# A change to a kernel

A Trainium2 kernel in raw Bass. Each change is traced through the code before it is run; then its result is given, and at the end why.

## The inputs

The reference program's inputs, by name, type and shape:

~~~text
x: float32 [32, 512, 512]
condB_dt: float32 [32]
itok_B_0_15: int32 [32]
L0_cond_A_grid: float32 [2, 512, 512]
L0_cond_B_grid: float32 [3, 512, 512]
L1_cond_down_W: float32 [128, 512]
L1_cond_down_b: float32 [128]
L1_cond_up_W: float32 [512, 128]
L1_cond_up_b: float32 [512]
L1_cond_expert_W: float32 [16, 128, 128]
L1_cond_expert_b: float32 [16, 128]
L1_cond_domain_emb: float32 [16, 128]
L1_cond_ln_gamma: float32 [512]
L1_cond_ln_beta: float32 [512]
~~~

## The kernel

This version passes the check below. Lines that stand in the diff are not repeated here, as marked.

~~~python
import concourse.bass as bass
from concourse import mybir
from contextlib import ExitStack
def stencil_adapter_kernel(nc, x, dt_b, expert_id, A_grid, B_grid, down_W, down_b, up_W, up_b,
                           expert_W, expert_b, domain_emb, ln_gamma, ln_beta, out):
    fp32, i32 = mybir.dt.float32, mybir.dt.int32
    ALU, ACT, AX = mybir.AluOpType, mybir.ActivationFunctionType, mybir.AxisListType
    NB, S, DD = x.shape
    A, E = down_b.shape[0], expert_b.shape[0]
    P = 128
# ... lines 11 to 16 stand in the diff
    V_UPB, V_DOWNB = ROWS, ROWS + CB
    GRAD = (3.0, -3.0, 1.0, 0.0)
    GRAD2 = (4.0, -6.0, 4.0, -1.0)
    EDGE = (-3.0, 4.0, -1.0)
    x_v = x.rearrange("b (p t) d -> b p (t d)", t=T)
    out_v = out.rearrange("b (p t) d -> b p (t d)", t=T)
    grid_v = [g.rearrange("c (p t) d -> c p t d", t=T) for g in (A_grid, B_grid)]
    comb_dram = nc.dram_tensor("comb_dram", [ROWS, P, DD + CB], fp32, kind="Internal").ap()
    ctx = ExitStack()
    with ctx:
        def sb(name, shape, dt=fp32):
            return ctx.enter_context(nc.sbuf_tensor(name, shape, dt))
        def pb(name, shape):
            return ctx.enter_context(nc.psum_tensor(name, shape, fp32))
        def sem(name):
            return ctx.enter_context(nc.semaphore(name))
        c_xp, c_xm, c_yp, c_ym, c_c, c_z = (sb(n, [P, T, DD]) for n in ("c_xp", "c_xm", "c_yp", "c_ym", "c_c", "c_z"))
        c_yghost = sb("c_yghost", [P, 2, T, 4])
# ... lines 35 to 41 stand in the diff
        vecT = sb("vecT", [P, P])
# ... lines 43 to 48 stand in the diff
        U, V, Yp, Ym, C = (sb(n, [P, 2, T, H]) for n in ("U", "V", "Yp", "Ym", "C"))
        Z = sb("Z", [P, T, DD])
        D = sb("D", [P, T, H])
        yg_part = sb("yg_part", [P, 2, T, 4])
        de_part = sb("de_part", [P, 2, T, 3])
        xT = sb("xT", [P, CB, S])
        xbT = sb("xbT", [P, CB, S])
        hT = sb("hT", [A, S])
        comb = sb("comb", [P, 2, DD + CB])
        total = sb("total", [P, 4, 2])
        neg_mean = sb("neg_mean", [P, 4, 2])
        squares = sb("squares", [P, 4, 2])
        spent = sb("spent", [P, 2, DD])
        var = sb("var", [P, 4, 2])
# ... lines 63 to 73 stand in the diff
        upN = U[:, 1, :, :].rearrange("p t h -> p (t h)")[:, 0:DD]
        vec_a = V[:, 0, 0, 0:P]
        vec_b = V[:, 1, 0, 0:P]
        expert = sb("expert", [A, 2, A])
# ... lines 78 to 91 stand in the diff
        comb_stored = [sem(f"comb_stored{k}") for k in range(2)]
        stored = [sem(f"stored{n}") for n in range(4)]
# ... lines 94 to 101 stand in the diff
            with eng.Fori(LEAD // 2, NB // 2 - 1) as i:
                body(i * 2, 0)
                body(i * 2 + 1, 1)
            body(NB - 2, 0), body(NB - 1, 1)
        def pair_of(b, k, h, back):
            q = b * 2 + (h - back)
            return (q, (2 * k + h - back) % 4) if known(q, 0) else None
# ... lines 109 to 127 stand in the diff
                sp.dma_start(expert[:, k, :], expert_W[i * 2 + k]).then_inc(expert_in[k], 16)
            def comb_stores(i, k):
                sp.wait_ge(s["comb_sb_ready"], i * 2 + (k + 1))
                sp.dma_start(comb_dram[i * 2 + k], comb[:, k, :]).then_inc(comb_stored[k], 16)
            for k in range(2):
                expert_loads(0, k)
            with sp.Fori(1, E // 2) as i:
                for k in range(2):
                    expert_loads(i, k)
                    comb_stores(i - 1, k)
            for k in range(2):
                comb_stores(E // 2 - 1, k)
            for k in range(2):
                comb_stores(E // 2, k)
            for k in range(2):
                sp.wait_ge(comb_stored[k], 16 * (E // 2 + 1))
            sp.wait_ge(s["rows_ready"], 1)
            def load_comb(b, k):
                e = sp.value_load(rows[0:1, bass.ds(b, 1)], min_val=0, max_val=ROWS - 1)
                sp.dma_start(comb[:, k, :], comb_dram[bass.ds(e, 1), :, :].rearrange("a p d -> p (a d)")).then_inc(comb_in[k], 16)
            load_comb(0, 0)
            def store_pair(q, slot):
                b2, th = q
                n = slot
                src = g[:, n, :, :].rearrange("p a d -> p (a d)")
                sp.dma_start(out_v[bass.ds(b2, 1), :, th * 2 * DD:(th + 1) * 2 * DD].rearrange("a p d -> p (a d)"),
                             src).then_inc(stored[n], 16)
            def body(b, k):
                last = isinstance(b, int) and b == NB - 1
                if not last:
                    if known(b):
# ... lines 159 to 164 stand in the diff
                    for back, th in ((3, 1), (2, 0)):
                        if known(b, back):
                            sp.wait_ge(s["out_ready"], (b - back) * 2 + (th + 1))
                            store_pair((b - back, th), (2 * (k - back) + th) % 4)
            all_batches(sp, body)
            for q in range(2 * NB - 5, 2 * NB):
                sp.wait_ge(s["out_ready"], q + 1)
                store_pair((q // 2, q % 2), q % 4)
            for n in range(4):
                sp.wait_ge(stored[n], 16 * (NB // 2))
        @block.gpsimd
        def _(pool):
            pool.memset(wide[:, :], 0.0).then_inc(s["seeded"], 1)
            for tile, value in ((minus_half, -0.5), (one_over_d, 1.0 / DD), (eps, EPS)):
                pool.memset(tile[:, :], value).then_inc(s["seeded"], 1)
# ... lines 180 to 201 stand in the diff
                pool.wait_ge(s["var_done"], q + 1)
                pool.tensor_tensor(out=var_eps[:, n, :], in0=var[:, n, :], in1=eps[:, :], op=ALU.add).then_inc(s["ve_done"], 1)
                pool.wait_ge(s["ve_done"], q + 1)
                pool.tensor_tensor(out=rstd[:, n, :], in0=var_eps[:, n, :], in1=minus_half[:, :], op=ALU.pow).then_inc(s["rstd_ready"], 1)
            def body(b, k):
                for h in range(2):
                    products(b, k, h)
            all_batches(pool, body)
            for q in range(2 * NB - 5, 2 * NB):
                inverse_deviation(q, q % 4)
        @block.scalar
# ... lines 213 to 219 stand in the diff
            act.wait_ge(s["zeroed"], 3)
            act.dma_start(vec_a[0:E, :], expert_b).then_inc(s["vecs_in"], 16)
            act.dma_start(vec_b[0:E, :], domain_emb).then_inc(s["vecs_in"], 16)
            act.dma_start(vec_b[KEEP0:KEEP0 + 1, :], domain_emb[0:1, :]).then_inc(s["vecs_in"], 16)
# ... lines 224 to 253 stand in the diff
                act.activation(comb[:, k, DD:DD + CB], biasT[:, :, bass.ds(i * 2 + k, 1)].rearrange("p c a -> p (c a)"), ACT.Copy)
                act.activation(comb[:, k, 0:DD], src, ACT.Copy).then_inc(s["comb_sb_ready"], 1)
            def comb_row(i, k):
                act.wait_ge(s["comb_ps_ready"], i * 2 + (k + 1))
                comb_out(i, k, y_ps[2 + k][:, :])
            for k in range(2):
                comb_row(0, k)
            with act.Fori(1, E // 2) as i:
                for k in range(2):
                    comb_row(i, k)
            for k in range(2):
                comb_out(E // 2, k, upT[:, :])
            def statistics(q, n):
                if known(q):
                    act.wait_ge(s["squares_done"], q * 2)
                for j in range(2):
                    act.wait_ge(s["y_ready"], q * 2 + (j + 1))
                    act.activation(spent[:, j, :], y_ps[2 * (n % 2) + j][:, :], ACT.Identity,
                                   accum_out=total[:, n, j:j + 1]).then_inc(s["total_done"], 1)
                act.wait_ge(s["total_done"], q * 2 + 2)
                act.activation(neg_mean[:, n, :], total[:, n, :], ACT.Copy, scale=-1.0 / DD).then_inc(s["mean_done"], 1)
                act.wait_ge(s["mean_done"], q + 1)
                for j in range(2):
                    act.activation(spent[:, j, :], y_ps[2 * (n % 2) + j][:, :], ACT.Square, bias=neg_mean[:, n, j:j + 1],
# ... lines 278 to 283 stand in the diff
                    act.wait_ge(s["h_ready"], b + 0)
                    act.wait_ge(s["xb_ready"], b * CB)
                for c in range(CB):
# ... lines 287 to 295 stand in the diff
                act.wait_ge(s["x_taken"], b * CB + CB)
# ... lines 297 to 308 stand in the diff
            pe.wait_ge(s["wide_ready"], 1)
            pe.wait_ge(s["down_in"], 16)
            for c in range(CB):
                last = pe.transpose(x_ps[0][:, c * P:c * P + P], downN[:, c * P:c * P + P], ident)
            last.then_inc(s["weights_t"], 1)
            pe.wait_ge(s["up_in"], 16)
            for c in range(CB):
# ... lines 316 to 322 stand in the diff
                last = pe.matmul(y_ps[0][:, c * P:c * P + ROWS], upT[:, c * P:c * P + P], vecT[:, 0:ROWS], start=True, stop=True)
            last.then_inc(s["bias_ps"], 1)
            def comb_row(i, k):
                pe.wait_ge(expert_in[k], i * 16 + 16)
                if known(i):
                    pe.wait_ge(s["comb_sb_ready"], i * 2 + (k - 1))
                pe.matmul(y_ps[2 + k][:, :], expert[:, k, :], upT[:, :], start=True, stop=True).then_inc(s["comb_ps_ready"], 1)
            for k in range(2):
                comb_row(0, k)
            with pe.Fori(1, E // 2) as i:
                for k in range(2):
                    comb_row(i, k)
            def stencil(b, k, h):
                if h == 0:
                    pe.wait_ge(f_in[k], batch_loads(b, k))
# ... lines 338 to 346 stand in the diff
                    for t in range(T):
                        add(f[:, k, t, cols], t, start=(t == 0))
                    for t in range(T):
                        add(C[:, h, t, loc], t)
                    for t in range(T):
                        add(Yp[:, h, t, loc], t)
                    for t in range(T):
                        add(Ym[:, h, t, loc], t)
                    for t in range(T):
                        add(U[:, h, t, loc], (t - 1) % T, shift_up if t == 0 else None)
                    for t in range(T):
# ... lines 358 to 364 stand in the diff
                for t in (2 * th, 2 * th + 1):
                    if t == 0:
                        pe.wait_ge(s["hid_ready"], b + 1)
                        pe.wait_ge(comb_in[k], batch_combs(b, k))
                        pe.wait_ge(s["xb_ready"], b * CB + CB)
                    if known(b):
                        pe.wait_ge(s["g_done"], (b - 1) * T + (t + 1))
                    pe.matmul(y_ps[t][:, :], hT[:, t * P:t * P + P], comb[:, k, 0:DD], start=True, stop=False, skip_group_check=True)
                    for c in range(CB):
# ... lines 374 to 392 stand in the diff
        @block.vector
        def _(dve):
            dve.memset(vec_a, 0.0).then_inc(s["zeroed"], 1)
# ... lines 396 to 407 stand in the diff
            dve.wait_ge(s["idx_step"], 3)
            dve.tensor_tensor(out=idx_w[:, 3, :], in0=idx_w[:, 0, :], in1=idx_w[:, 1, :], op=ALU.add).then_inc(s["idx_step"], 1)
            dve.wait_ge(s["idx_step"], 4)
# ... lines 411 to 417 stand in the diff
                    r = j if side == 0 else 3 - j
                    col = j if side == 0 else DD - 4 + j
                    sign = 1.0 if side == 0 else -1.0
                    w = c_yghost[:, side, :, j]
                    dve.tensor_scalar(w, c_yp[:, :, col], 0.5 * GRAD2[r], None, ALU.mult).then_inc(s["edge_ready"], 1)
                    n_edge += 1
                    if GRAD[r]:
                        dve.wait_ge(s["edge_ready"], n_edge)
# ... lines 426 to 463 stand in the diff
                                                  op0=ALU.mult, op1=ALU.mult))
                    step(dve.scalar_tensor_tensor(out=rb0[:, r, :], in0=rb0[:, r, :], scalar=w_grad2[:, r:r + 1], in1=rf[:, r, :],
# ... lines 466 to 478 stand in the diff
                    step(dve.tensor_scalar(e, z[:, col:col + 1], -sign * EDGE[0], None, ALU.mult))
                    settle()
                    for jj, wgt in ((j1, EDGE[1]), (j2, EDGE[2])):
# ... lines 482 to 488 stand in the diff
                dve.wait_ge(s["u_ready"], b + 1)
                if known(b):
                    dve.wait_ge(s["x_ready"], (b - 1) * CB + (2 * h + 2))
                z0, z1 = (0, H + 1) if h == 0 else (H + 1, DD)
                dve.tensor_tensor(out=Z[:, :, z0:z1], in0=u[:, k, :, z0:z1], in1=c_z[:, :, z0:z1], op=ALU.mult).then_inc(s["z_done"], 1)
# ... lines 494 to 500 stand in the diff
                else:
                    dve.tensor_tensor(out=D[:, :, 0:H - 1], in0=Z[:, :, H + 1:DD], in1=Z[:, :, H - 1:DD - 2], op=ALU.subtract).then_inc(s["d_done"], 1)
                dve.wait_ge(s["edge_parts"], n + 1)
# ... lines 504 to 515 stand in the diff
                for j in range(2):
                    dve.wait_ge(s["squares_done"], q * 2 + (j + 1))
                    dve.scalar_tensor_tensor(out=g[:, n, j, :], in0=y_ps[2 * (n % 2) + j][:, :], scalar=neg_mean[:, n, j:j + 1],
                                             in1=gamma[:, :], op0=ALU.add, op1=ALU.mult).then_inc(s["g_done"], 1)
            def finish(q, n):
                dve.wait_ge(s["rstd_ready"], q + 1)
                dve.wait_ge(s["g_done"], q * 2 + 2)
                for j in range(2):
                    last = dve.scalar_tensor_tensor(out=g[:, n, j, :], in0=g[:, n, j, :], scalar=rstd[:, n, j:j + 1], in1=beta[:, :],
                                                    op0=ALU.mult, op1=ALU.add)
                last.then_inc(s["out_ready"], 1)
            def norm_slot(b, k, h):
                for back, what in ((4, centre), (5, finish)):
                    q = pair_of(b, k, h, back)
                    if q:
                        what(*q)
            def body(b, k):
                for h in range(2):
                    row_terms(b, k, h)
                    if isinstance(b, int) and (b, h) == (0, 0):
                        row_ghosts()
                    norm_slot(b, k, h)
            dve.wait_ge(s["weights_t"], 2)
            all_batches(dve, body)
            for m in range(5):
                q = 2 * NB - 4 + m
                if q < 2 * NB:
                    centre(q, q % 4)
                finish(q - 1, (q - 1) % 4)
_INS = ['x', 'condB_dt', 'itok_B_0_15', 'L0_cond_A_grid', 'L0_cond_B_grid', 'L1_cond_down_W', 'L1_cond_down_b',
        'L1_cond_up_W', 'L1_cond_up_b', 'L1_cond_expert_W', 'L1_cond_expert_b', 'L1_cond_domain_emb',
        'L1_cond_ln_gamma', 'L1_cond_ln_beta']
def kernel(**inputs):
    import numpy as _np
    import concourse.bacc as _bacc
    from concourse import mybir as _mybir
    from concourse.bass_utils import run_bass_kernel_spmd as _run
    nc = _bacc.Bacc("TRN2", target_bir_lowering=False, num_devices=1)
    arrays, args = {}, []
    for name in _INS:
        a = _np.ascontiguousarray(inputs[name])
        arrays[f"in_{name}_dram"] = a
        args.append(nc.dram_tensor(f"in_{name}_dram", a.shape, _mybir.dt.from_np(a.dtype), kind="ExternalInput").ap())
    args.append(nc.dram_tensor("out_0_dram", inputs["x"].shape, _mybir.dt.float32, kind="ExternalOutput").ap())
    stencil_adapter_kernel(nc, *args)
    r = _run(nc, [arrays], core_ids=[0])
    return r.results[0]["out_0_dram"]
~~~

## The check

Each version is built for the chip and then run in the instruction-level simulator with its race detector on. The run must end, and the outputs must be finite and agree with the reference within bounds. A version can fail by a data race, a semaphore race, a deadlock, NaN or inf, wrong values, a read of memory that it has not written, or a refusal by the build. The simulator fills memory that was never written with NaN and refuses most reads of bytes that still belong to an earlier tile. The race detector takes semaphore waits and drains, with what follows from them, as order. Queue order serves between TensorE's matmuls and transposes, except in the row-tile case below; on another engine it does not order a compute instruction's write after an earlier compute instruction's read, whatever the distance. It also counts as data races, when nothing orders them, two engines on one PSUM bank and 32-partition quadrant, reads included; two matmuls from different row tiles of one tiling mode into one bank and quadrant; and two Pool instructions in which different Q7 cores both read or both write the same 16 partitions, the cores being counted from each operand's start partition. A wait on an engine's compute instruction covers its earlier compute instructions. Most reads of SBUF or PSUM bytes last written under another tensor's name are refused, padding included.

## Change 1, to the kernel above

~~~diff
--- before.py
+++ after.py
@@ -11,6 +11,7 @@
     T = S // P
     CB = DD // P
     H = DD // 2
+    EDGE_OPS = 20
     LEAD = 4
     EPS = 1e-5
     KEEP0, KEEPN, ROWS = E, E + 1, E + 2
@@ -35,7 +36,7 @@
         c_dedge = sb("c_dedge", [P, 2, T, 3])
         wide = sb("wide", [P, P + 4])
         ident, shift_up, shift_down = wide[:, 2:P + 2], wide[:, 3:P + 3], wide[:, 1:P + 1]
-        dts = sb("dts", [P, NB])
+        dts = sb("dts", [P, 2])
         gamma, beta = sb("gamma", [P, DD]), sb("beta", [P, DD])
         downT = sb("downT", [P, CB, A])
         upT = sb("upT", [A, DD])
@@ -43,6 +44,7 @@
         biasT = sb("biasT", [P, CB, ROWS])
         rows = sb("rows", [1, NB], i32)
         ghosts = sb("ghosts", [P, DD])
+        picks = sb("picks", [P, 2 * NB])
         minus_half, one_over_d, eps = (sb(n, [P, 2]) for n in ("minus_half", "one_over_d", "eps"))
         f = sb("f", [P, 2, T, DD])
         u = sb("u", [P, 2, T, DD])
@@ -63,11 +65,10 @@
         var_eps = sb("var_eps", [P, 4, 2])
         rstd = sb("rstd", [P, 4, 2])
         g = sb("g", [P, 4, 2, DD])
-        rf = sb("rf", [2 * NB, T, DD])
-        rb2 = sb("rb2", [2 * NB, T, DD])
-        ra0, rb0 = xT[0:2 * NB, :, :], xbT[0:2 * NB, :, :]
-        w_grad, w_grad2, w_z = (sb(n, [2 * NB, 4]) for n in ("w_grad", "w_grad2", "w_z"))
-        dt2 = sb("dt2", [2 * NB, 1])
+        rf, rb2 = (sb(n, [P, 2, DD]) for n in ("rf", "rb2"))
+        ra0, rb0 = xT[:, 0:2, :], xbT[:, 0:2, :]
+        w_grad, w_grad2, w_z = (sb(n, [P, 2]) for n in ("w_grad", "w_grad2", "w_z"))
+        dt2 = sb("dt2", [P, 1])
         halfX, halfY = g[:, 0:2, :, :], g[:, 2:4, :, :]
         flat = lambda v: v.rearrange("p a b d -> p (a b d)")
         downN = U[:, 0, :, :].rearrange("p t h -> p (t h)")[:, 0:DD]
@@ -78,14 +79,15 @@
         idx_i = sb("idx_i", [1, NB], i32)
         idx_w = sb("idx_w", [1, 4, NB])
         x_ps = [pb(f"x_ps{n}", [P, S]) for n in range(2)]
-        h_ps = pb("h_ps", [A, S])
+        u_ps = pb("u_ps", [P, T, H])
         y_ps = [pb(f"y_ps{n}", [P, DD]) for n in range(T)]
-        names = ("grid_in small_in border_in vecs_in zeroed seeded wide_ready down_in up_in "
-                 "half_ready coef_ready edge_ready weights_t weights_ready vec_sum vec_t vec_ready bias_ps bias_ready "
+        names = ("small_in border_in vecs_in zeroed seeded wide_ready down_in up_in "
+                 "half_ready sum_ready c_ready z_ready coef_ready edge_ready weights_t weights_ready vec_sum vec_t vec_ready bias_ps bias_ready "
                  "comb_ps_ready comb_sb_ready border_step ghosts_ready idx_step rows_ready "
-                 "u_ready z_done d_done xp_done edge_parts edges_done xm_done uv_done y_done "
+                 "picks_ready u_ready u_ps_ready z_done d_done xp_done edge_parts edges_done xm_done uv_done y_done "
                  "x_ready x_taken xb_ready h_ready hid_ready y_ready total_done mean_done squares_done g_done var_done ve_done rstd_ready out_ready")
         s = {n: sem(n) for n in names.split()}
+        grid_in = {n: sem(f"grid_in_{n}") for n in ("A0", "B0", "A1", "B1", "B2")}
         f_in = [sem(f"f_in{k}") for k in range(2)]
         comb_in = [sem(f"comb_in{k}") for k in range(2)]
         expert_in = [sem(f"expert_in{k}") for k in range(2)]
@@ -94,8 +96,9 @@
         def known(n, least=1):
             return not isinstance(n, int) or n >= least
         def batch_loads(b, k):
+            return (b - k) * 16 + 32
+        def batch_combs(b, k):
             return (b - k) * 8 + 16
-        batch_combs = batch_loads
         def all_batches(eng, body):
             for b in range(LEAD):
                 body(b, b % 2)
@@ -109,19 +112,24 @@
         block = ctx.enter_context(nc.Block())
         @block.sync
         def _(sp):
-            sp.dma_start(c_ym[:, :, :], grid_v[0][1]).then_inc(s["grid_in"], 16)
-            sp.dma_start(c_yp[:, :, :], grid_v[1][1]).then_inc(s["grid_in"], 16)
-            sp.dma_start(c_xp[:, :, :], grid_v[1][0]).then_inc(s["grid_in"], 16)
-            sp.dma_start(c_xm[:, :, :], grid_v[0][0]).then_inc(s["grid_in"], 16)
-            sp.dma_start(c_z[:, :, :], grid_v[1][2]).then_inc(s["grid_in"], 16)
+            sp.dma_start(c_xp[:, :, :], grid_v[1][0]).then_inc(grid_in["B0"], 16)
+            sp.dma_start(c_xm[:, :, :], grid_v[0][0]).then_inc(grid_in["A0"], 16)
+            sp.dma_start(c_yp[:, :, :], grid_v[1][1]).then_inc(grid_in["B1"], 16)
+            sp.dma_start(c_ym[:, :, :], grid_v[0][1]).then_inc(grid_in["A1"], 16)
             sp.dma_start(f[:, 0, :, :], x_v[0]).then_inc(f_in[0], 16)
+            sp.dma_start(dts[:, 0:1], dt_b[0:1].partition_broadcast(P)).then_inc(f_in[0], 16)
+            sp.dma_start(c_z[:, :, :], grid_v[1][2]).then_inc(grid_in["B2"], 16)
+            for m in range(2):
+                for side in range(2):
+                    r0 = 2 * m + (0, S - 4)[side]
+                    p0 = 2 * NB * m + NB * side
+                    p1 = p0 + NB
+                    sp.dma_start(rf[p0:p1, :, :], x[:, r0:r0 + 2, :]).then_inc(s["border_in"], 16)
+                    sp.dma_start(dt2[p0:p1, :], dt_b.rearrange("(b a) -> b a", a=1)).then_inc(s["border_in"], 16)
+                    for dst, src in ((ra0[p0:p1], A_grid[0]), (rb0[p0:p1], B_grid[0]), (rb2[p0:p1, :, :], B_grid[2])):
+                        sp.dma_start(dst, src[r0:r0 + 2, :].partition_broadcast(NB)).then_inc(s["border_in"], 16)
             sp.dma_start(f[:, 1, :, :], x_v[1]).then_inc(f_in[1], 16)
-            for side, r0 in ((0, 0), (1, S - 4)):
-                p0, p1 = side * NB, (side + 1) * NB
-                sp.dma_start(rf[p0:p1, :, :], x[:, r0:r0 + 4, :]).then_inc(s["border_in"], 16)
-                sp.dma_start(dt2[p0:p1, :], dt_b.rearrange("(b a) -> b a", a=1)).then_inc(s["border_in"], 16)
-                for dst, src in ((ra0[p0:p1], A_grid[0]), (rb0[p0:p1], B_grid[0]), (rb2[p0:p1, :, :], B_grid[2])):
-                    sp.dma_start(dst, src[r0:r0 + 4, :].partition_broadcast(NB)).then_inc(s["border_in"], 16)
+            sp.dma_start(dts[:, 1:2], dt_b[1:2].partition_broadcast(P)).then_inc(f_in[1], 16)
             def expert_loads(i, k):
                 if known(i):
                     sp.wait_ge(s["comb_ps_ready"], i * 2 + (k - 1))
@@ -159,6 +167,7 @@
                         sp.wait_ge(s["x_ready"], b * CB)
                         sp.dma_start(f[:, 1 - k, :, :], x_v[bass.ds(b + 1, 1), :, :].rearrange("a p d -> p (a d)")
                                      ).then_inc(f_in[1 - k], 16)
+                        sp.dma_start(dts[:, 1 - k:2 - k], dt_b[bass.ds(b + 1, 1)].partition_broadcast(P)).then_inc(f_in[1 - k], 16)
                         sp.wait_ge(s["y_ready"], b * T)
                     load_comb(b + 1, 1 - k)
                 if known(b, 2):
@@ -180,22 +189,28 @@
             pool.wait_ge(s["seeded"], 1)
             pool.affine_select(out=wide[:, :], in_=wide[:, :], compare_op=ALU.not_equal, fill=1.0,
                                base=2, pattern=[[-1, P + 4]], channel_multiplier=1).then_inc(s["wide_ready"], 1)
-            pool.wait_ge(s["coef_ready"], 6)
+            pool.wait_ge(s["half_ready"], 2)
+            pool.tensor_tensor(out=c_c[:, :, :], in0=halfX.rearrange("p a b d -> p (a b) d"), in1=halfY.rearrange("p a b d -> p (a b) d"),
+                               op=ALU.add).then_inc(s["sum_ready"], 1)
+            pool.wait_ge(s["coef_ready"], 4)
             pool.wait_ge(s["vec_t"], 1)
             def products(b, k, h):
                 J = slice(H * h, H * h + H)
                 pool.wait_ge(s["u_ready"], b + 1)
                 if known(b):
                     pool.wait_ge(s["x_ready"], (b - 1) * CB + (2 * h + 2))
-                pool.tensor_tensor(out=V[:, h, :, :], in0=u[:, k, :, J], in1=c_xm[:, :, J], op=ALU.mult).then_inc(s["xm_done"], 1)
+                a, lo, n = (1, 0, H - 1) if h == 0 else (0, H - 1, H)
+                pool.tensor_tensor(out=Ym[:, h, :, a:a + n], in0=u[:, k, :, lo:lo + n], in1=c_ym[:, :, lo:lo + n], op=ALU.mult)
                 q = pair_of(b, k, h, 5)
                 if q:
                     inverse_deviation(*q)
-                a, lo, n = (1, 0, H - 1) if h == 0 else (0, H - 1, H)
-                pool.tensor_tensor(out=Ym[:, h, :, a:a + n], in0=u[:, k, :, lo:lo + n], in1=c_ym[:, :, lo:lo + n], op=ALU.mult)
                 lo, n = (1, H) if h == 0 else (H + 1, H - 1)
-                pool.tensor_tensor(out=Yp[:, h, :, 0:n], in0=u[:, k, :, lo:lo + n], in1=c_yp[:, :, lo:lo + n], op=ALU.mult)
-                pool.tensor_tensor(out=C[:, h, :, :], in0=u[:, k, :, J], in1=c_c[:, :, J], op=ALU.mult).then_inc(s["y_done"], 1)
+                last = pool.tensor_tensor(out=Yp[:, h, :, 0:n], in0=u[:, k, :, lo:lo + n], in1=c_yp[:, :, lo:lo + n], op=ALU.mult)
+                if h == 0:
+                    if isinstance(b, int) and b == 0:
+                        pool.wait_ge(s["c_ready"], 1)
+                    last = pool.tensor_tensor(out=C[:, h, :, :], in0=u[:, k, :, J], in1=c_c[:, :, J], op=ALU.mult)
+                last.then_inc(s["y_done"], 1)
             def inverse_deviation(q, n):
                 pool.wait_ge(s["squares_done"], q * 2 + 2)
                 pool.tensor_tensor(out=var[:, n, :], in0=squares[:, n, :], in1=one_over_d[:, :], op=ALU.mult).then_inc(s["var_done"], 1)
@@ -213,7 +228,6 @@
         def _(act):
             act.dma_start(downN, down_W).then_inc(s["down_in"], 16)
             act.dma_start(upN.rearrange("p (c a) -> p c a", c=CB), up_W.rearrange("(c p) a -> p c a", p=P)).then_inc(s["up_in"], 16)
-            act.dma_start(dts[:, :], dt_b.partition_broadcast(P)).then_inc(s["small_in"], 16)
             act.dma_start(idx_i[:, :], expert_id.rearrange("(a b) -> a b", a=1)).then_inc(s["small_in"], 16)
             act.dma_start(gamma[:, :], ln_gamma.partition_broadcast(P)).then_inc(s["small_in"], 16)
             act.dma_start(beta[:, :], ln_beta.partition_broadcast(P)).then_inc(s["small_in"], 16)
@@ -224,30 +238,40 @@
             act.dma_start(vec_b[KEEPN:KEEPN + 1, :], domain_emb[E - 1:E, :]).then_inc(s["vecs_in"], 16)
             act.dma_start(vec_b[V_UPB:V_UPB + CB, :], up_b.rearrange("(c p) -> c p", p=P)).then_inc(s["vecs_in"], 16)
             act.dma_start(vec_b[V_DOWNB:V_DOWNB + 1, :], down_b.rearrange("(a p) -> a p", a=1)).then_inc(s["vecs_in"], 16)
-            act.wait_ge(s["grid_in"], 80)
+            act.wait_ge(grid_in["B0"], 16)
+            act.activation(flat(halfX), c_xp[:, :, :].rearrange("p t d -> p (t d)"), ACT.Copy, scale=0.5).then_inc(s["half_ready"], 1)
+            act.wait_ge(grid_in["B1"], 16)
             act.activation(flat(halfY), c_yp[:, :, :].rearrange("p t d -> p (t d)"), ACT.Copy, scale=0.5).then_inc(s["half_ready"], 1)
-            act.activation(flat(halfX), c_xp[:, :, :].rearrange("p t d -> p (t d)"), ACT.Copy, scale=0.5).then_inc(s["half_ready"], 1)
             def scale_by_dt(b, k):
                 act.wait_ge(f_in[k], batch_loads(b, k))
                 if known(b, 2):
                     act.wait_ge(s["uv_done"], (b - 1) * 2)
                     act.wait_ge(s["y_done"], (b - 1) * 2)
                 act.activation(u[:, k, :, :].rearrange("p t d -> p (t d)"), f[:, k, :, :].rearrange("p t d -> p (t d)"),
-                               ACT.Copy, scale=dts[:, bass.ds(b, 1)]).then_inc(s["u_ready"], 1)
+                               ACT.Copy, scale=dts[:, k:k + 1]).then_inc(s["u_ready"], 1)
+            def scale_half(b, k, h):
+                if known(b) or h:
+                    act.wait_ge(s["uv_done"], b * 2 + h)
+                act.activation(u_ps[:, :, :], f[:, k, :, H * h:H * h + H], ACT.Copy,
+                               scale=dts[:, k:k + 1]).then_inc(s["u_ps_ready"], 1)
+            scale_by_dt(0, 0)
+            scale_half(0, 0, 0)
+            act.wait_ge(s["edge_ready"], EDGE_OPS)
+            act.activation(c_z[:, :, :].rearrange("p t d -> p (t d)"), c_z[:, :, :].rearrange("p t d -> p (t d)"), ACT.Copy, scale=0.25).then_inc(s["z_ready"], 1)
+            act.wait_ge(s["sum_ready"], 1)
+            act.activation(c_c[:, :, :].rearrange("p t d -> p (t d)"), c_c[:, :, :].rearrange("p t d -> p (t d)"), ACT.Copy, scale=-2.0).then_inc(s["c_ready"], 1)
             act.wait_ge(s["weights_t"], 1)
             act.activation(downT[:, :, :].rearrange("p c a -> p (c a)"), x_ps[0][:, :], ACT.Copy).then_inc(s["weights_ready"], 1)
             act.wait_ge(s["weights_t"], 2)
             act.activation(upT[:, :], x_ps[1][:, :], ACT.Copy).then_inc(s["weights_ready"], 1)
             act.wait_ge(s["vec_t"], 1)
-            act.activation(vecT[:, :], h_ps[:, 0:P], ACT.Copy).then_inc(s["vec_ready"], 1)
+            act.activation(vecT[:, :], y_ps[1][:, 0:P], ACT.Copy).then_inc(s["vec_ready"], 1)
             act.wait_ge(s["vec_ready"], 1)
             act.wait_ge(s["bias_ps"], 1)
             for c in range(CB):
                 act.activation(biasT[:, c, :], y_ps[0][:, c * P:c * P + ROWS], ACT.Identity,
                                bias=vecT[:, V_UPB + c:V_UPB + c + 1]).then_inc(s["bias_ready"], 1)
             act.wait_ge(s["bias_ready"], CB)
-            act.wait_ge(s["small_in"], 64)
-            scale_by_dt(0, 0)
             def comb_out(i, k, src):
                 if known(i):
                     act.wait_ge(comb_stored[k], i * 16)
@@ -278,6 +302,9 @@
                                    accum_out=squares[:, n, j:j + 1]).then_inc(s["squares_done"], 1)
             def body(b, k):
                 last = isinstance(b, int) and b == NB - 1
+                scale_half(b, k, 1)
+                if known(b, 2):
+                    statistics((b - 2) * 2 + 1, (2 * k + 1) % 4)
                 if not last:
                     scale_by_dt(b + 1, 1 - k)
                 if known(b):
@@ -287,9 +314,12 @@
                     act.wait_ge(s["x_ready"], b * CB + (c + 1))
                     if isinstance(b, int) and b == 0 and c == 0:
                         act.wait_ge(s["ghosts_ready"], 1)
-                    act.activation(xT[:, c, :], x_ps[c % 2][:, :], ACT.Relu).then_inc(s["x_taken"], 1)
-                    if c == 1 and known(b):
-                        statistics((b - 1) * 2, (2 * (k - 1)) % 4)
+                    act.activation(xT[:, c, :], x_ps[(c + k) % 2][:, :], ACT.Relu).then_inc(s["x_taken"], 1)
+                    if c == 1:
+                        if known(b):
+                            statistics((b - 1) * 2, (2 * (k - 1)) % 4)
+                        if not last:
+                            scale_half(b + 1, 1 - k, 0)
                 act.wait_ge(comb_in[k], batch_combs(b, k))
                 if known(b):
                     act.wait_ge(s["y_ready"], b * T)
@@ -297,12 +327,10 @@
                 for c in range(CB):
                     act.activation(xbT[:, c, :], xT[:, c, :], ACT.Identity,
                                    bias=comb[:, k, DD + c:DD + c + 1]).then_inc(s["xb_ready"], 1)
-                if known(b):
-                    statistics((b - 1) * 2 + 1, (2 * (k - 1) + 1) % 4)
                 act.wait_ge(s["h_ready"], b + 1)
-                act.activation(hT[:, :], h_ps[:, :], ACT.Gelu, bias=vecT[:, V_DOWNB:V_DOWNB + 1]).then_inc(s["hid_ready"], 1)
+                act.activation(hT[:, :], x_ps[(CB + k) % 2][:, :], ACT.Gelu, bias=vecT[:, V_DOWNB:V_DOWNB + 1]).then_inc(s["hid_ready"], 1)
             all_batches(act, body)
-            for q in range(2 * NB - 2, 2 * NB):
+            for q in range(2 * NB - 3, 2 * NB):
                 statistics(q, q % 4)
         @block.tensor
         def _(pe):
@@ -316,7 +344,7 @@
                 last = pe.transpose(x_ps[1][:, c * P:c * P + P], upN[:, c * P:c * P + P], ident)
             last.then_inc(s["weights_t"], 1)
             pe.wait_ge(s["vec_sum"], 1)
-            pe.transpose(h_ps[:, 0:P], vec_a, ident).then_inc(s["vec_t"], 1)
+            pe.transpose(y_ps[1][:, 0:P], vec_a, ident).then_inc(s["vec_t"], 1)
             pe.wait_ge(s["weights_ready"], 2)
             pe.wait_ge(s["vec_ready"], 1)
             for c in range(CB):
@@ -338,9 +366,11 @@
                 pe.wait_ge(s["y_done"], b * 2 + (h + 1))
                 pe.wait_ge(s["uv_done"], b * 2 + (h + 1))
                 for c in (2 * h, 2 * h + 1):
-                    if known(b) or c >= 2:
+                    if c >= 2:
                         pe.wait_ge(s["x_taken"], b * CB + (c - 1))
-                    bank, cols, loc = x_ps[c % 2], slice(c * P, c * P + P), slice((c % 2) * P, (c % 2) * P + P)
+                    elif known(b):
+                        pe.wait_ge(*((s["x_taken"], b * CB), (s["hid_ready"], b + 0))[c])
+                    bank, cols, loc = x_ps[(c + k) % 2], slice(c * P, c * P + P), slice((c % 2) * P, (c % 2) * P + P)
                     def add(term, t_out, shift=None, start=False):
                         pe.matmul(bank[:, t_out * P:t_out * P + P], term, ident if shift is None else shift, start=start, stop=False,
                                   is_transpose=(shift is None), skip_group_check=True)
@@ -358,7 +388,7 @@
                         add(V[:, h, t, loc], (t + 1) % T, shift_down if t == T - 1 else None)
                     if isinstance(b, int) and b == 0 and c == 0:
                         pe.wait_ge(s["ghosts_ready"], 1)
-                    pick = wide[:, 2:P + 2].rearrange("p (s b) -> p b s", b=NB)[:, bass.ds(b, 1), 0:2].rearrange("p a s -> p (a s)")
+                    pick = picks[:, :].rearrange("p (s b) -> p b s", b=NB)[:, bass.ds(b, 1), :].rearrange("p a s -> p (a s)")
                     pe.matmul(bank[:, 0:S:S - 1], ghosts[:, cols], pick, start=False, stop=True,
                               skip_group_check=True).then_inc(s["x_ready"], 1)
             def up(b, k, th):
@@ -374,19 +404,17 @@
                         last = pe.matmul(y_ps[t][:, c * P:c * P + P], xbT[:, c, t * P:t * P + P], ident, start=False,
                                          stop=(c == CB - 1), is_transpose=True, skip_group_check=True)
                     last.then_inc(s["y_ready"], 1)
-            def down(b):
+            def down(b, k):
                 pe.wait_ge(s["x_taken"], b * CB + CB)
-                if known(b):
-                    pe.wait_ge(s["hid_ready"], b + 0)
                 for c in range(CB):
-                    last = pe.matmul(h_ps[:, :], downT[:, c, :], xT[:, c, :], start=(c == 0), stop=(c == CB - 1))
+                    last = pe.matmul(x_ps[(CB + k) % 2][:, :], downT[:, c, :], xT[:, c, :], start=(c == 0), stop=(c == CB - 1))
                 last.then_inc(s["h_ready"], 1)
             def body(b, k):
                 for h in range(2):
                     stencil(b, k, h)
                     if known(b):
                         up(b - 1, 1 - k, h)
-                down(b)
+                down(b, k)
             all_batches(pe, body)
             for th in range(2):
                 up(NB - 1, 1, th)
@@ -396,12 +424,15 @@
             dve.memset(vec_b, 0.0).then_inc(s["zeroed"], 1)
             dve.memset(ghosts[:, :], 0.0).then_inc(s["zeroed"], 1)
             for r in range(4):
+                p0, col = 2 * NB * (r // 2), slice(r % 2, r % 2 + 1)
                 for w, first, last, scale in ((w_grad, GRAD[r], -GRAD[3 - r], 0.5), (w_grad2, GRAD2[r], GRAD2[3 - r], 0.5),
                                               (w_z, GRAD[r], -GRAD[3 - r], 0.25)):
-                    dve.memset(w[0:NB, r:r + 1], first * scale)
-                    dve.memset(w[NB:2 * NB, r:r + 1], last * scale).then_inc(s["border_step"], 1)
+                    dve.memset(w[p0:p0 + NB, col], first * scale)
+                    dve.memset(w[p0 + NB:p0 + 2 * NB, col], last * scale).then_inc(s["border_step"], 1)
             n_border = [12]
-            dve.wait_ge(s["small_in"], 64)
+            dve.wait_ge(s["wide_ready"], 1)
+            dve.tensor_tensor(out=picks[:, :], in0=ident[:, 0:2 * NB], in1=ident[:, 2 * NB:4 * NB], op=ALU.add).then_inc(s["picks_ready"], 1)
+            dve.wait_ge(s["small_in"], 48)
             dve.tensor_scalar(idx_w[:, 0, :], idx_i[:, :], 0.0, float(E - 1), ALU.max, ALU.min).then_inc(s["idx_step"], 1)
             dve.tensor_scalar(idx_w[:, 1, :], idx_i[:, :], 0.0, float(KEEP0), ALU.is_lt, ALU.mult).then_inc(s["idx_step"], 1)
             dve.tensor_scalar(idx_w[:, 2, :], idx_i[:, :], float(E - 1), float(KEEPN - (E - 1)), ALU.is_gt, ALU.mult).then_inc(s["idx_step"], 1)
@@ -411,7 +442,18 @@
             dve.tensor_tensor(out=rows[:, :], in0=idx_w[:, 3, :], in1=idx_w[:, 2, :], op=ALU.add).then_inc(s["rows_ready"], 1)
             dve.wait_ge(s["vecs_in"], 96)
             dve.tensor_tensor(out=vec_a, in0=vec_a, in1=vec_b, op=ALU.add).then_inc(s["vec_sum"], 1)
-            dve.wait_ge(s["grid_in"], 80)
+            def grids(plus, minus, half, n):
+                hv = half.rearrange("p a b d -> p (a b) d")
+                dve.wait_ge(s["half_ready"], n + 1)
+                dve.scalar_tensor_tensor(out=plus[:, :, :], in0=minus[:, :, :], scalar=-0.5, in1=hv,
+                                         op0=ALU.mult, op1=ALU.add).then_inc(s["coef_ready"], 1)
+                dve.wait_ge(s["coef_ready"], 1 + 2 * n)
+                dve.scalar_tensor_tensor(out=minus[:, :, :], in0=minus[:, :, :], scalar=0.5, in1=hv,
+                                         op0=ALU.mult, op1=ALU.add).then_inc(s["coef_ready"], 1)
+            dve.wait_ge(grid_in["A0"], 16)
+            grids(c_xp, c_xm, halfX, 0)
+            dve.wait_ge(grid_in["A1"], 16)
+            dve.wait_ge(grid_in["B1"], 16)
             n_edge = 0
             for side in range(2):
                 for j in range(4):
@@ -426,38 +468,31 @@
                         dve.scalar_tensor_tensor(out=w, in0=c_ym[:, :, col], scalar=0.5 * sign * GRAD[r], in1=w,
                                                  op0=ALU.mult, op1=ALU.add).then_inc(s["edge_ready"], 1)
                         n_edge += 1
+            dve.wait_ge(s["edge_ready"], n_edge)
+            grids(c_yp, c_ym, halfY, 1)
+            dve.wait_ge(grid_in["B2"], 16)
+            for side in range(2):
                 for j in range(3):
                     r = j if side == 0 else 2 - j
                     col = j if side == 0 else DD - 3 + j
                     sign = 1.0 if side == 0 else -1.0
                     dve.tensor_scalar(c_dedge[:, side, :, j], c_z[:, :, col], 0.25 * sign * EDGE[r], None, ALU.mult).then_inc(s["edge_ready"], 1)
                     n_edge += 1
-            dve.wait_ge(s["edge_ready"], n_edge)
-            dve.scalar_tensor_tensor(out=c_c[:, :, :], in0=c_xp[:, :, :], scalar=-1.0, in1=c_yp[:, :, :],
-                                     op0=ALU.mult, op1=ALU.subtract).then_inc(s["coef_ready"], 1)
-            dve.tensor_scalar(c_z[:, :, :], c_z[:, :, :], 0.25, None, ALU.mult).then_inc(s["coef_ready"], 1)
-            dve.wait_ge(s["coef_ready"], 2)
-            for n, (plus, minus, half) in enumerate(((c_yp, c_ym, halfY), (c_xp, c_xm, halfX))):
-                dve.wait_ge(s["half_ready"], n + 1)
-                hv = half.rearrange("p a b d -> p (a b) d")
-                dve.scalar_tensor_tensor(out=plus[:, :, :], in0=minus[:, :, :], scalar=-0.5, in1=hv,
-                                         op0=ALU.mult, op1=ALU.add).then_inc(s["coef_ready"], 1)
-                dve.wait_ge(s["coef_ready"], 3 + 2 * n)
-                dve.scalar_tensor_tensor(out=minus[:, :, :], in0=minus[:, :, :], scalar=0.5, in1=hv,
-                                         op0=ALU.mult, op1=ALU.add).then_inc(s["coef_ready"], 1)
-            dve.wait_ge(s["coef_ready"], 6)
+            assert n_edge == EDGE_OPS
+            dve.wait_ge(s["edge_ready"], EDGE_OPS)
+            dve.wait_ge(s["coef_ready"], 4)
+            dve.wait_ge(s["z_ready"], 1)
             def row_ghosts():
-                R = 2 * NB
                 def step(ins):
                     ins.then_inc(s["border_step"], 1)
                     n_border[0] += 1
                 def settle():
                     dve.wait_ge(s["border_step"], n_border[0])
-                dve.wait_ge(s["border_in"], 160)
+                dve.wait_ge(s["border_in"], 20 * 16)
                 settle()
                 step(dve.tensor_scalar(rf[:, :, :], rf[:, :, :], dt2[:, :], None, ALU.mult))
                 settle()
-                for r in range(4):
+                for r in range(2):
                     step(dve.scalar_tensor_tensor(out=rb2[:, r, :], in0=rb2[:, r, :], scalar=w_z[:, r:r + 1], in1=rf[:, r, :],
                                                   op0=ALU.mult, op1=ALU.mult))
                     step(dve.scalar_tensor_tensor(out=ra0[:, r, :], in0=ra0[:, r, :], scalar=w_grad[:, r:r + 1], in1=rf[:, r, :],
@@ -466,13 +501,10 @@
                                                   op0=ALU.mult, op1=ALU.mult))
                 settle()
                 step(dve.tensor_tensor(out=ra0[:, :, :], in0=ra0[:, :, :], in1=rb0[:, :, :], op=ALU.add))
-                step(dve.tensor_tensor(out=rb2[:, 0:2, :], in0=rb2[:, 0:2, :], in1=rb2[:, 2:4, :], op=ALU.add))
-                settle()
-                step(dve.tensor_tensor(out=ra0[:, 0:2, :], in0=ra0[:, 0:2, :], in1=ra0[:, 2:4, :], op=ALU.add))
                 step(dve.tensor_tensor(out=rb2[:, 0, :], in0=rb2[:, 0, :], in1=rb2[:, 1, :], op=ALU.add))
                 settle()
                 step(dve.tensor_tensor(out=ra0[:, 0, :], in0=ra0[:, 0, :], in1=ra0[:, 1, :], op=ALU.add))
-                z, d = rb2[:, 0, :], rb2[:, 2, :]
+                z, d = rb2[:, 0, :], rb2[:, 1, :]
                 step(dve.tensor_tensor(out=d[:, 1:DD - 1], in0=z[:, 0:DD - 2], in1=z[:, 2:DD], op=ALU.subtract))
                 for col, j1, j2, sign in ((0, 1, 2, 1.0), (DD - 1, DD - 2, DD - 3, -1.0)):
                     e = d[:, col:col + 1]
@@ -482,7 +514,7 @@
                         step(dve.scalar_tensor_tensor(out=e, in0=z[:, jj:jj + 1], scalar=-sign * wgt, in1=e, op0=ALU.mult, op1=ALU.add))
                         settle()
                 dve.wait_ge(s["zeroed"], 3)
-                dve.tensor_tensor(out=ghosts[0:R, :], in0=ra0[:, 0, :], in1=d, op=ALU.add).then_inc(s["ghosts_ready"], 1)
+                dve.tensor_tensor(out=ghosts[:, :], in0=ra0[:, 0, :], in1=d, op=ALU.add).then_inc(s["ghosts_ready"], 1)
             def row_terms(b, k, h):
                 n = b * 2 + h
                 J = slice(H * h, H * h + H)
@@ -494,7 +526,6 @@
                 e4, e3 = ((0, 4), (0, 3)) if h == 0 else ((DD - 4, DD), (DD - 3, DD))
                 dve.tensor_tensor(out=yg_part[:, h, :, :], in0=u[:, k, :, e4[0]:e4[1]], in1=c_yghost[:, h, :, :], op=ALU.mult)
                 dve.tensor_tensor(out=de_part[:, h, :, :], in0=u[:, k, :, e3[0]:e3[1]], in1=c_dedge[:, h, :, :], op=ALU.mult).then_inc(s["edge_parts"], 1)
-                dve.tensor_tensor(out=U[:, h, :, :], in0=u[:, k, :, J], in1=c_xp[:, :, J], op=ALU.mult).then_inc(s["xp_done"], 1)
                 dve.wait_ge(s["z_done"], n + 1)
                 if h == 0:
                     dve.tensor_tensor(out=D[:, :, 1:H], in0=Z[:, :, 2:H + 1], in1=Z[:, :, 0:H - 1], op=ALU.subtract).then_inc(s["d_done"], 1)
@@ -504,12 +535,19 @@
                 ghost, edge = (Ym[:, h, :, 0:1], D[:, :, 0:1]) if h == 0 else (Yp[:, h, :, H - 1:H], D[:, :, H - 1:H])
                 dve.tensor_reduce(ghost, yg_part[:, h, :, :], AX.X, ALU.add)
                 dve.tensor_reduce(edge, de_part[:, h, :, :], AX.X, ALU.add).then_inc(s["edges_done"], 1)
+                dve.wait_ge(s["u_ps_ready"], n + 1)
+                if h == 1:
+                    if isinstance(b, int) and b == 0:
+                        dve.wait_ge(s["c_ready"], 1)
+                    dve.tensor_tensor(out=C[:, h, :, :], in0=u_ps[:, :, :], in1=c_c[:, :, J], op=ALU.mult)
+                dve.tensor_tensor(out=U[:, h, :, :], in0=u_ps[:, :, :], in1=c_xp[:, :, J], op=ALU.mult).then_inc(s["xp_done"], 1)
+                dve.tensor_tensor(out=u_ps[:, :, :], in0=u_ps[:, :, :], in1=c_xm[:, :, J], op=ALU.mult).then_inc(s["xm_done"], 1)
                 dve.wait_ge(s["d_done"], n + 1)
+                dve.wait_ge(s["edges_done"], n + 1)
                 dve.wait_ge(s["xp_done"], n + 1)
-                dve.wait_ge(s["edges_done"], n + 1)
                 dve.tensor_tensor(out=U[:, h, :, :], in0=U[:, h, :, :], in1=D[:, :, :], op=ALU.add)
                 dve.wait_ge(s["xm_done"], n + 1)
-                dve.tensor_tensor(out=V[:, h, :, :], in0=V[:, h, :, :], in1=D[:, :, :], op=ALU.subtract).then_inc(s["uv_done"], 1)
+                dve.tensor_tensor(out=V[:, h, :, :], in0=u_ps[:, :, :], in1=D[:, :, :], op=ALU.subtract).then_inc(s["uv_done"], 1)
             def centre(q, n):
                 if known(q, 4):
                     dve.wait_ge(stored[n], (q - n) * 4)
~~~

### Trace

1. The diff, hunk by hunk.
- Constants: EDGE_OPS = 20 added.
- SBUF: dts becomes [P, 2]; picks [P, 2*NB] is new; rf, rb2, ra0, rb0, w_* and dt2 go to P partitions and two rows.
- PSUM: h_ps goes and u_ps [P, T, H] arrives. Semaphores: grid_in splits in five; sum_ready, c_ready, z_ready, picks_ready and u_ps_ready arrive.
- batch_loads counts 32 per load; batch_combs keeps 16.
- sync: grid order, border loads in four groups, dts loaded with f.
- gpsimd: c_c sum; V product dropped; C only for h == 0.
- scalar: scale_half into u_ps; c_z and c_c scaling; statistics moved; x_ps bank rotates with k; hT reads x_ps.
- tensor: vec transpose to y_ps[1]; rotated banks, picks, down(b, k) into x_ps.
- vector: picks, grids(), border arithmetic on two rows, C for h == 1, U and V through u_ps.

2. Sizes. y_ps of T = 4 tiles and "2 * th, 2 * th + 1" give T = 4, S = 512; DD = 512, H = 256, CB = 4. The row groups 4*NB cover 128 partitions if NB = 32. PSUM: x_ps 2 banks, u_ps 4*256*4 = 4096 bytes = 2 banks, y_ps 4 banks. That is 8 of 8, so it fits.

3. Does the count of loads fit? f[:, 0] and dts[:, 0:1] each add 16 to f_in[0]. For b = 0, k = 0 the wait is 32; for b = 2 it is 64; for b = 31, k = 1 it is 512 = 16 loads of 32. Full totals are awaited. Reloading dts[:, 1-k:2-k] at batch b sits behind "sp.wait_ge(s["x_ready"], b * CB)", which follows PE's uv_done wait for batch b-1, h = 1. That in turn follows scale_half's read. Closed.

4. Border data. The loads are 2*2*(1+1+3) = 20, matching "20 * 16". With p = 64m + 32*side + b, picks = ident[:, 0:64] + ident[:, 64:128] sums both m groups into column (side, b). picks_ready is awaited by nobody. Is picks safe for PE? PE waits for ghosts_ready at b = 0, c = 0, and that DVE instruction is later than picks on the same engine, so its wait covers picks. rb2[:, 1] as d is written only after the settle that follows its read in the sum.

5. Edge count: each side has 4 multiplies and 3 additions (GRAD has one zero), so 14, plus 6 for c_dedge, makes 20. The c_z scaling on ScalarE waits for edge_ready 20, so the unscaled c_z has been read. DVE then waits for z_ready before Z.

6. Coefficients. grids writes c_xp after half_ready 1, and ScalarE now makes halfX first. Then "dve.wait_ge(s["coef_ready"], 1 + 2 * n)" stands between the read of minus and its overwriting. c_yp is read by the ghost edges before grids(c_yp, ...) after the edge_ready wait. c_c: Pool waits for half_ready 2, ScalarE for sum_ready, Pool and DVE for c_ready in batch 0. Nothing is open here.

7. x_ps rotation. In batch b stencil column c uses bank (c + k) % 2 and down uses bank k. Next batch, k' = 1-k: c = 0 uses bank 1-k, last used by c = 3 of the previous batch, and waits x_taken b*CB. c = 1 uses the bank of the previous down, and waits hid_ready b. down itself follows x_taken b*CB + 4. These banks are ordered.

8. Could the moved waits lock? ScalarE in body(b) first waits uv_done 2b+1. That needs row_terms(b, 0), whose u_ps_ready 2b+1 came from scale_half(b, .., 0) in the body before, and centre(2b-5), whose statistics ran in body b-1. At c == 1 the wait is uv_done 2b+2, which needs row_terms(b, 1), u_ps_ready 2b+2 (already given at the body's start) and centre(2b-4), whose statistics also ran in body b-1. For b = 0 no q exists yet; the tail does q = 2*NB-3 to 2*NB-1. No cycle shows.

9. u_ps between engines. ScalarE writes u_ps after uv_done b*2 + h, and V's subtraction, the last reader, carries that increment. DVE waits u_ps_ready n+1. Each DVE op has one PSUM input, and the PSUM output is fp32, so the operands are legal.

10. u_ps within DVE. For h == 0 the order is:
"dve.tensor_tensor(out=U[:, h, :, :], in0=u_ps[:, :, :], ...).then_inc(s["xp_done"], 1)"
"dve.tensor_tensor(out=u_ps[:, :, :], in0=u_ps[:, :, :], in1=c_xm[:, :, J], op=ALU.mult).then_inc(s["xm_done"], 1)".
The first reads both banks of u_ps; the second overwrites the same bytes. Is there a wait between them? None: the last wait before is u_ps_ready n+1, met by ScalarE. "dve.wait_ge(s["xp_done"], n + 1)" exists, but comes after the overwriting instruction, just before the addition into U.

11. Can something else order it? At n = 0 u_ps_ready 1 says only that ScalarE wrote. edges_done and d_done are awaited later, and their instructions are earlier than U, so they would not cover it anyway. Queue order on an engine other than TensorE does not order a write after an earlier read under this check. The Trainium skill's VectorE page does describe a per-op DRAIN as a start-to-start gap, yet warns that it does not make same-engine dependences safe in the read-after-write case; a held start is not claimed either, and semaphore order is what the check counts. For h == 1 the C product also reads u_ps just before, again with no wait ahead of the overwrite.

12. The kernel's other in-place steps show the contrast. grids puts a coef_ready wait between reading minus and writing it; ScalarE waits xb_ready b*CB before rewriting xT. D's rewriting at h = 1 is covered by the z_done n+1 wait, since that Z instruction is behind the V subtraction. Only the u_ps multiply has nothing.

13. Weighing. The other new accesses close: dts, picks, the border rows, rotated banks, c_c. The unordered write of u_ps after the U read occurs in every half-batch, from batch 0, h = 0, on every schedule. The values would probably be right, so the forecast is that the race detector reports a data race on u_ps.

Verdict before the run: it fails with a data race (chance of passing: 8 in 100).

### Result

The version failed with a data race.

~~~text
RaceCondition: Single-core race (core 0)
WRITE(V) without proper synchronization with prior op READ(V) which is PE instruction #9, but this WRITE is only synchronized with PE instructions through #8.
Prior Instruction I-1175 :  PE Matmult wait:S[vec_sum]>=1 out=[dt.float32@y_ps1_set:[[512, 128], [1, 128]]] in=[dt.float32@wide_set+2:[[132, 128], [1, 128]], dt.float32@V_set:[[2048, 128], [1, 128]]] start_tensor_calc=True stop_tensor_calc=True is_transpose=True tile_size=(128, 128) tile_position=(0, 0)  update:S[vec_t]++1
Current Instruction I-2510 : DVE TensorTensor wait:S[xm_done]>=1 out=[dt.float32@V_set:[[2048, 128], [1, 1024]]] in=[dt.float32@u_ps_set:[[1024, 128], [1, 1024]], dt.float32@D_set:[[1024, 128], [1, 1024]]] op=AluOpType.subtract  update:S[uv_done]++1
~~~

## Trying a fix

The message sets DVE's write of V, `in0=u_ps` minus D, against PE's transpose of `vec_a`, PE instruction #9; DVE is ordered only through #8. `vec_a` and `vec_b` lie inside V. The change took the V product from Pool, which waits for vec_t 1, and raises xm_done on DVE itself. DVE's `dve.wait_ge(s["weights_t"], 2)` covers the transposes before #9, and `scale_by_dt(0, 0)` now runs before ScalarE's vec_t wait. A repair must order DVE's first V write after vec_t 1; one wait before all_batches covers both halves and DVE's own vec_b read. Step 10's missing wait is a related point which the message does not name: no wait stands between the reads of u_ps and its overwrite, so the xp_done wait moves up.

~~~diff
--- before.py
+++ after.py
@@ -542,8 +542,8 @@
                     dve.tensor_tensor(out=C[:, h, :, :], in0=u_ps[:, :, :], in1=c_c[:, :, J], op=ALU.mult)
                 dve.tensor_tensor(out=U[:, h, :, :], in0=u_ps[:, :, :], in1=c_xp[:, :, J], op=ALU.mult).then_inc(s["xp_done"], 1)
+                dve.wait_ge(s["xp_done"], n + 1)
                 dve.tensor_tensor(out=u_ps[:, :, :], in0=u_ps[:, :, :], in1=c_xm[:, :, J], op=ALU.mult).then_inc(s["xm_done"], 1)
                 dve.wait_ge(s["d_done"], n + 1)
                 dve.wait_ge(s["edges_done"], n + 1)
-                dve.wait_ge(s["xp_done"], n + 1)
                 dve.tensor_tensor(out=U[:, h, :, :], in0=U[:, h, :, :], in1=D[:, :, :], op=ALU.add)
                 dve.wait_ge(s["xm_done"], n + 1)
@@ -575,4 +575,5 @@
                     norm_slot(b, k, h)
             dve.wait_ge(s["weights_t"], 2)
+            dve.wait_ge(s["vec_t"], 1)
             all_batches(dve, body)
             for m in range(5):
~~~

The vec_t increment sits on the transpose that reads vec_a, so every later DVE write of V follows it. PE needs only weights and vec_sum for it, and DVE raises vec_sum earlier, so no cycle arises. The moved xp_done wait covers the U read and, for h == 1, the C read, both earlier on DVE. No count or space changes. The remaining risk is another race hidden behind this one. Chance of passing: 84 in 100.

The patched version passed the check.

The pass confirms that DVE's vec_t wait cures the V race. The moved xp_done wait adds order between the reads and the overwrite of `u_ps`; its need is not proven, and the patched version was not run on a chip. "PE needs only weights and vec_sum" is false: PE first waits for wide_ready 1 too. Pool's vec_t wait now guards no V write.

## Why change 1 failed

A write after another engine's read must be ordered by a semaphore wait or a drain, or by what follows from them. The check takes these as order, and the Trainium skill's architecture page calls unsynchronised access by independent engines a real hazard. Before the change Pool's product, behind its own vec_t wait, was V's first writer in the loop, and DVE's subtraction followed that product through xm_done. DVE's u_ready wait gave the same order, since `scale_by_dt(0, 0)` stood behind ScalarE's vec_t wait. The change removed both paths. If the subtraction overtook the transpose, a chip would get a wrong vecT; whether it would was not run.

The trace in hindsight. The outcome was reached by a wrong cause. Steps 10 to 13 decided on the `u_ps` overwrite after the U read; the message names V and PE.

Step 12, "Only the u_ps multiply has nothing": the V subtraction also lacked a wait, on vec_t.

Step 13, "The other new accesses close": V's new first writer was never traced, though step 1 noted "V product dropped". Its forecast that "the race detector reports a data race on u_ps" is false.

The `u_ps` overwrite stands ahead of the V subtraction in DVE's queue, yet the failing run reports only the latter. The patched version orders both; in the failing run the overwrite ran ahead of the reported subtraction and was not reported, so the check did not refuse it there; the chip question stays open. The bank rotation, loads and edge counts recount correctly.

To carry over. When a change moves the first write of a buffer to another engine, list every alias of that buffer and check that the new first writer is ordered after the earlier readers of each alias, by a wait that moved with it or by another one. A signal raised earlier than before may no longer carry that order.
